# A change to a kernel

A Trainium2 kernel in Tile for eight cores. Each change is traced through the code before it is run; then its result is given, and at the end why.

## The inputs

From the reference program:

~~~python
kernel_name = 'mk_seq_preln_d1_jaxref_r4_fee550'
~~~

The reference program's inputs, by name, type and shape, before any split over the cores:

~~~text
L0_attn_x: bfloat16 [8, 1024, 256]
L0_attn_Wq: bfloat16 [256, 128]
L0_attn_Wk: bfloat16 [256, 128]
L0_attn_Wv: bfloat16 [256, 256]
L0_attn_Wg: bfloat16 [256, 256]
L0_attn_Wgk1: bfloat16 [256, 16]
L0_attn_Wgk2: bfloat16 [16, 128]
L0_attn_bgk2: bfloat16 [128]
L0_attn_Wout: bfloat16 [256, 256]
L0_attn_rms_w: bfloat16 [64]
L0_ffn_ln1_w: bfloat16 [256]
L0_ffn_ln2_w: bfloat16 [256]
L0_ffn_wq: bfloat16 [256, 256]
L0_ffn_wk: bfloat16 [256, 256]
L0_ffn_wv: bfloat16 [256, 256]
L0_ffn_wo: bfloat16 [256, 256]
L0_ffn_gate_w: bfloat16 [8, 256]
L0_ffn_w1: bfloat16 [8, 512, 256]
L0_ffn_w2: bfloat16 [8, 256, 512]
L0_ffn_w3: bfloat16 [8, 512, 256]
~~~

## The kernel

This version passes the check below.

~~~python
import concourse.bass as bass
import concourse.tile as tile
from concourse import mybir
from concourse.masks import make_identity
F32 = mybir.dt.float32
FR = mybir.dt.float32r
BF = mybir.dt.bfloat16
F16 = mybir.dt.float16
I32 = mybir.dt.int32
U8 = mybir.dt.uint8
ACT = mybir.ActivationFunctionType
ALU = mybir.AluOpType
AX = mybir.AxisListType
GROUP = [list(range(8))]
EPS = 1e-5
NT, NB, BQ = 8, 4, 256
CAP = 128
SQRT_MAGIC = 532487669 - (1 << 31)
RSQRT_MAGIC = 0x5F3759DF
WM = 3072
def input_shard_spec():
    c = ("core_a", "core_b", "hbm")
    return {
        "L0_attn_x": (c, None, None),
        "L0_ffn_w1": (c, None, None),
        "L0_ffn_w2": (c, None, None),
        "L0_ffn_w3": (c, None, None),
    }
def kernel(tc, ins, outs):
    nc = tc.nc
    I = {k.replace("L0_", ""): v for k, v in ins.items()}
    out = outs[0]
    V, S, G, T = nc.vector, nc.scalar, nc.gpsimd, nc.tensor
    from contextlib import ExitStack
    with ExitStack() as es:
        cp = es.enter_context(tc.sbuf_pool(name="const", bufs=1))
        bp = es.enter_context(tc.sbuf_pool(name="big", bufs=1))
        pro = ExitStack()
        ps0 = pro.enter_context(tc.psum_pool(name="ps0", bufs=1))
        mmp = [ps0, 2]
        def sc(dt=F32):
            return ps0.tile([128, 512] if dt == F32 else [128, 1024], dt, name="sc", bufs=6)
        def mm(dt=F32):
            return mmp[0].tile([128, 512] if dt == F32 else [128, 1024], dt, name="mm", bufs=mmp[1])
        es2 = ExitStack()
        gp = es2.enter_context(tc.sbuf_pool(name="gla", bufs=1))
        wp = es2.enter_context(tc.sbuf_pool(name="gwork", bufs=2))
        xt = bp.tile([128, NT, 256], BF, name="xt")
        xv = I["attn_x"][:, :, :].rearrange("o (c p) d -> p (o c) d", p=128)
        for c in range(0, NT, 2):
            (nc.sync if c % 4 == 0 else nc.scalar).dma_start(xt[:, c:c + 2, :], xv[:, c:c + 2, :])
        def load(name, shape, src, eng=nc.sync, dt=BF, pool=cp):
            t = pool.tile(shape, dt, name=name)
            eng.dma_start(t[:], src)
            return t
        wqk = cp.tile([128, 2, 256], BF, name="wqk")
        nc.sync.dma_start(wqk[:, :, 0:128], I["attn_Wq"][:, :].rearrange("(c p) n -> p c n", p=128))
        nc.sync.dma_start(wqk[:, :, 128:256], I["attn_Wk"][:, :].rearrange("(c p) n -> p c n", p=128))
        wg1 = load("wg1", [128, 2, 16], I["attn_Wgk1"][:, :].rearrange("(c p) n -> p c n", p=128), G)
        wg2 = load("wg2", [16, 128], I["attn_Wgk2"][:, :], G)
        bgk = load("bgk", [128, 1], I["attn_bgk2"].rearrange("(p o) -> p o", o=1), G)
        wvg = cp.tile([128, 2, 512], BF, name="wvg")
        nc.sync.dma_start(wvg[:, :, 0:256], I["attn_Wv"][:, :].rearrange("(c p) n -> p c n", p=128))
        nc.sync.dma_start(wvg[:, :, 256:512], I["attn_Wg"][:, :].rearrange("(c p) n -> p c n", p=128))
        l1w = load("l1w", [128, 2], I["ffn_ln1_w"].rearrange("(c p) -> p c", p=128), G)
        l2w = load("l2w", [128, 2], I["ffn_ln2_w"].rearrange("(c p) -> p c", p=128), G)
        nat = {n: load("n" + n, [128, 2, 256], I["ffn_" + n][:, :].rearrange("(c p) n -> p c n", p=128)) for n in ("wq", "wk", "wv", "wo")}
        w1n = load("w1n", [128, 4, 256], I["ffn_w1"][:, :, :].rearrange("o (c p) h -> p (o c) h", p=128), nc.sync, pool=gp)
        w3n = load("w3n", [128, 4, 256], I["ffn_w3"][:, :, :].rearrange("o (c p) h -> p (o c) h", p=128), nc.sync, pool=gp)
        w2n = load("w2n", [128, 2, 512], I["ffn_w2"][:, :, :].rearrange("o (c p) i -> p (o c) i", p=128), nc.sync, pool=gp)
        wo1 = load("wo1", [128, 2, 256], I["attn_Wout"][:, :].rearrange("(c p) n -> p c n", p=128))
        rw = cp.tile([128, 2], BF, name="rw")
        rmsw = I["attn_rms_w"].rearrange("(p o) -> p o", o=1)
        for h in range(2):
            nc.sync.dma_start(rw[64 * h:64 * h + 64, 0:1], rmsw)
        gwr = load("gwr", [8, 256], I["ffn_gate_w"][:, :], nc.sync)
        idb = cp.tile([128, 128], BF, name="idb")
        make_identity(nc, idb[:])
        idh = cp.tile([128, 128], F16, name="idh")
        G.tensor_copy(idh[:], idb[:])
        iota1 = cp.tile([128, CAP], F16, name="iota1")
        G.iota(iota1[:], pattern=[[1, CAP]], base=1, channel_multiplier=0, allow_small_or_imprecise_dtypes=True)
        onesq = cp.tile([128, 128], F16, name="onesq")
        G.memset(onesq[:], 1.0)
        upto = cp.tile([128, 128], F16, name="upto")
        G.affine_select(out=upto[:], in_=onesq[:], compare_op=ALU.is_ge, fill=0.0, base=0, pattern=[[1, 128]], channel_multiplier=-1)
        def block_mask(name, width, blk_p, blk_f, val):
            m = cp.tile([128, width], BF, name=name)
            G.memset(m[:], val)
            n = width // blk_f
            G.affine_select(out=m[:], in_=m[:], compare_op=ALU.is_ge, fill=0.0, base=0, pattern=[[-blk_p, n], [0, blk_f]], channel_multiplier=1)
            G.affine_select(out=m[:], in_=m[:], compare_op=ALU.is_ge, fill=0.0, base=blk_p - 1, pattern=[[blk_p, n], [0, blk_f]], channel_multiplier=-1)
            return m
        keep = gp.tile([128, 512], F32, name="keep")
        G.memset(keep[:], 1.0)
        G.memset(keep[:].rearrange("p (c t) -> p c t", t=128)[:, :, 0:1], 0.0)
        ktil = [gp.tile([128, 4, 4, 128], BF, name=f"ktil{i}") for i in range(2)]
        for i in range(2):
            V.memset(ktil[i][:].rearrange("p a b c -> p (a b c)").bitcast(F32), 0.0)
        bm64 = block_mask("bm64", 256, 32, 64, 1.0)
        bm16 = block_mask("bm16", 128, 16, 16, 12.25 / 512)
        onesel = cp.tile([128, 4], F32, name="onesel")
        G.memset(onesel[:], 1.0)
        for op_base, mul in ((-16, 1), (16, -1)):
            G.affine_select(out=onesel[:], in_=onesel[:], compare_op=ALU.is_ge, fill=0.0, base=op_base, pattern=[[-32 * mul, 4]], channel_multiplier=mul)
        onec = cp.tile([128, 1], F32, name="onec")
        V.reduce_sum(onec[:], onesel[:], axis=AX.X)
        bgf = cp.tile([128, 1], F32, name="bgf")
        V.tensor_copy(bgf[:], bgk[:])
        l1f = cp.tile([128, 2], F32, name="l1f")
        V.tensor_copy(l1f[:], l1w[:])
        l1q = cp.tile([128, 2], F32, name="l1q")
        V.tensor_scalar(l1q[:], l1w[:], 0.25, None, op0=ALU.mult)
        l2f = cp.tile([128, 2], F32, name="l2f")
        V.tensor_copy(l2f[:], l2w[:])
        rwf = cp.tile([128, 1], F32, name="rwf")
        V.tensor_scalar(rwf[:], rw[:, 0:1], 0.5, None, op0=ALU.mult)
        wqP = cp.tile([128, 2, 16, 32], F16, name="wqP")
        wkP = cp.tile([128, 2, 16, 32], F16, name="wkP")
        wkv = cp.tile([128, 2, 512], F16, name="wkv")
        wq2 = cp.tile([128, 2, 256], F16, name="wq2")
        woT = cp.tile([128, 2, 256], F16, name="woT")
        G.memset(wqP[:], 0.0)
        G.memset(wkP[:], 0.0)
        nmp = [cp.tile([128, 16, 32], BF, name=f"nmp{i}") for i in range(2)]
        for a in nmp:
            G.memset(a[:], 0.0)
        Va = bp.tile([128, NT, 16, 17], F16, name="Va")
        G.memset(Va[:].rearrange("p a b c -> p (a b) c")[:, :, 16:17], 1.0)
        def rsqrt(dst, src, n):
            y = wp.tile([128, n], F32, name=f"rs_y{n}")
            t = wp.tile([128, n], F32, name=f"rs_t{n}")
            V.tensor_scalar(y[:].bitcast(I32), src.bitcast(I32), -0.5, float(RSQRT_MAGIC), op0=ALU.mult, op1=ALU.add)
            for it in range(2):
                V.scalar_tensor_tensor(t[:], y[:], -0.5, y[:], op0=ALU.mult, op1=ALU.mult)
                V.tensor_tensor(t[:], t[:], src, op=ALU.mult)
                V.scalar_tensor_tensor(dst if it == 1 else y[:], t[:], 1.5, y[:], op0=ALU.add, op1=ALU.mult)
        def transpose_many(dst, srcs, ident, dt, copy, tile_fn=None):
            t = (tile_fn or sc)(dt)[:].rearrange("p (n t) -> p n t", t=128)
            n = len(srcs)
            for i, s in enumerate(srcs):
                T.transpose(t[:, i, :], s, ident[:])
            copy(dst, t[:, 0:n, :])
        def ln_stats(src, mv, cs):
            for c in cs:
                st = wp.tile([128, 6], F32, name="bnst")
                V.bn_stats(st[:], src[:, c, :])
                V.bn_aggr(mv[:, c, :], st[:])
        mv = cp.tile([128, NT, 2], F32, name="mv1")
        ve = cp.tile([128, NT], F32, name="ve1")
        rs1 = cp.tile([128, NT], F32, name="rs1")
        nm1 = cp.tile([128, NT], F32, name="nm1")
        y1 = gp.tile([128, NT, 256], F16, name="y1")
        yT = gp.tile([128, 2, 1024], F16, name="yT")
        qT = gp.tile([128, 1024], F16, name="qT")
        kT = gp.tile([128, 1024], F16, name="kT")
        z1 = gp.tile([16, 1024], F16, name="z1")
        zb = gp.tile([128, 1024], F32, name="zb")
        az = gp.tile([128, 1024], F32, name="az")
        vg = gp.tile([128, NT, 512], F16, name="vg")
        for hf in range(2):
            cs = range(4 * hf, 4 * hf + 4)
            h4 = slice(4 * hf, 4 * hf + 4)
            sl = slice(512 * hf, 512 * hf + 512)
            ln_stats(xt, mv, cs)
            V.tensor_scalar(ve[:, h4], mv[:, h4, 1], EPS, None, op0=ALU.add)
            rsqrt(rs1[:, h4], ve[:, h4], 4)
            V.scalar_tensor_tensor(nm1[:, h4], mv[:, h4, 0], -1.0, rs1[:, h4], op0=ALU.mult, op1=ALU.mult)
            for c in cs:
                V.tensor_scalar(y1[:, c, :], xt[:, c, :], rs1[:, c:c + 1], nm1[:, c:c + 1], op0=ALU.mult, op1=ALU.add)
            for k in range(2):
                transpose_many(yT[:, k, sl].rearrange("p (c t) -> p c t", t=128), [y1[:, c, 128 * k:128 * k + 128] for c in cs], idh, F16, S.copy)
            p = sc()
            for k in range(2):
                T.matmul(p[0:16, :], lhsT=wg1[:, k, :], rhs=yT[:, k, sl], start=(k == 0), stop=(k == 1))
            S.copy(z1[:, sl], p[0:16, :])
            p = sc()
            T.matmul(p[:], lhsT=wg2[:, :], rhs=z1[:, sl], start=True, stop=True)
            S.activation(zb[:, sl], p[:], ACT.Identity, bias=bgf[:, 0:1])
            S.activation(az[:, sl], zb[:, sl], ACT.Abs)
            V.tensor_scalar(zb[:, sl], zb[:, sl], 0.0, -48.0, op0=ALU.min, op1=ALU.max)
        S.activation(az[:], az[:], ACT.Exp, scale=-1.0)
        S.activation(az[:], az[:], ACT.Ln, bias=1.0)
        for hf in range(2):
            sl = slice(512 * hf, 512 * hf + 512)
            for dst, w in ((kT, wqk[:, :, 128:256]), (qT, wqk[:, :, 0:128])):
                p = sc()
                for k in range(2):
                    T.matmul(p[:], lhsT=w[:, k, :], rhs=yT[:, k, sl], start=(k == 0), stop=(k == 1))
                V.tensor_copy(dst[:, sl], p[:])
        for hf in range(2):
            sl = slice(512 * hf, 512 * hf + 512)
            V.tensor_tensor(zb[:, sl], zb[:, sl], az[:, sl], op=ALU.subtract)
            V.tensor_tensor_scan(az[:, sl], keep[:], zb[:, sl], 0.0, op0=ALU.mult, op1=ALU.add)
        for c in range(NT):
            p = sc()
            for k in range(2):
                T.matmul(p[:], lhsT=yT[:, k, 128 * c:128 * c + 128], rhs=wvg[:, k, :], start=(k == 0), stop=(k == 1))
            S.copy(vg[:, c, :], p[:])
        v, gg = vg[:, :, 0:256], vg[:, :, 256:512]
        x1 = bp.tile([128, NT, 256], F32, name="x1")
        ynT = bp.tile([128, 2, 1024], F16, name="ynT")
        KT = bp.tile([128, 4, 1024], FR, name="KT")
        ktm = zb[:, 0:512].bitcast(BF).rearrange("p (c d) -> p c d", d=256)
        mv2 = cp.tile([128, NT, 2], F32, name="mv2")
        vv = cp.tile([128, 2, 8], F32, name="vv")
        rr = cp.tile([128, 2, 8], F32, name="rr")
        nn = cp.tile([128, 2, 8], F32, name="nn")
        rs2 = cp.tile([128, NT], F32, name="rs2")
        nm2 = cp.tile([128, NT], F32, name="nm2")
        Mw = cp.tile([128, 2, 256], BF, name="Mw")
        GL = []
        for hf in range(2):
            sl = slice(512 * hf, 512 * hf + 512)
            G3 = az[:, sl].rearrange("p (c t) -> p c t", t=128)
            G32 = az[:, sl].rearrange("p (u t) -> p u t", t=32)
            k3 = kT[:, sl].rearrange("p (c t) -> p c t", t=128)
            qtil = gp.tile([128, 512], BF, name="qtil", bufs=2)
            qhat = gp.tile([128, 512], FR, name="qhat", bufs=2)
            khat = gp.tile([128, 512], BF, name="khat", bufs=2)
            khT = gp.tile([128, 4, 128], BF, name="khT", bufs=2)
            dec = gp.tile([128, 4], F32, name="dec", bufs=2)
            def arg():
                return gp.tile([128, 512], F32, name="ar", bufs=3)
            def exb():
                return gp.tile([128, 512], BF, name="exb", bufs=3)
            a = arg()
            G.tensor_tensor(a[:].rearrange("p (c t) -> p c t", t=128), G3[:, :, 127:128].to_broadcast([128, 4, 128]), G3, op=ALU.subtract)
            x = exb()
            S.activation(x[:], a[:], ACT.Exp, scale=1.0 / 16)
            V.tensor_tensor(khat[:], x[:], kT[:, sl], op=ALU.mult)
            S.activation(dec[:], G3[:, :, 127], ACT.Exp, scale=1.0 / 16)
            transpose_many(khT[:], [khat[:, 128 * c:128 * c + 128] for c in range(4)], idb, BF, S.copy)
            for i in range(4):
                w = 32 * i + 32
                a = arg()[:].rearrange("p (c t) -> p c t", t=128)[:, :, 0:w]
                (G if i == 3 else V).tensor_tensor(a, G3[:, :, 32 * i + 15:32 * i + 16].to_broadcast([128, 4, w]), G3[:, :, 0:w], op=ALU.subtract)
                x = exb()[:].rearrange("p (c t) -> p c t", t=128)[:, :, 0:w]
                S.activation(x, a, ACT.Exp, scale=1.0 / 16)
                V.tensor_tensor(ktil[hf][:, :, i, 0:w], x, k3[:, :, 0:w], op=ALU.mult)
            a = arg()
            V.tensor_tensor(a[:].rearrange("p (u t) -> p u t", t=32), G32, G32[:, :, 15:16].to_broadcast([128, 16, 32]), op=ALU.subtract)
            x = exb()
            S.activation(x[:], a[:], ACT.Exp, scale=1.0 / 16)
            V.tensor_tensor(qtil[:], x[:], qT[:, sl], op=ALU.mult)
            x = exb()
            S.activation(x[:], az[:, sl], ACT.Exp, scale=1.0 / 16)
            V.tensor_tensor(qhat[:], x[:], qT[:, sl], op=ALU.mult)
            A = gp.tile([128, 4, 4, 128], F16, name="A", bufs=2)
            st = [sc() for _ in range(4)]
            for c in range(4):
                for i in range(4):
                    for h in range(4):
                        T.matmul(st[h][:, 128 * c + 32 * i:128 * c + 32 * i + 32], lhsT=ktil[hf][32 * h:32 * h + 32, c, i, :], rhs=qtil[32 * h:32 * h + 32, 128 * c + 32 * i:128 * c + 32 * i + 32], start=True, stop=True)
            for h in range(4):
                (S.copy if h % 2 else V.tensor_copy)(A[:, h], st[h][:].rearrange("p (c t) -> p c t", t=128))
                G.affine_select(out=A[:, h], in_=A[:, h], compare_op=ALU.is_ge, fill=0.0, base=0, pattern=[[0, 4], [1, 128]], channel_multiplier=-1)
            GL.append((qhat, khT, dec, A))
            h4 = slice(4 * hf, 4 * hf + 4)
            tg = gp.tile([128, 4, 256], F16, name="tg")
            S.activation(tg[:], gg[:, h4, :], ACT.Tanh, scale=0.5)
            G.tensor_tensor(tg[:], tg[:], gg[:, h4, :], op=ALU.mult)
            G.tensor_tensor(gg[:, h4, :], tg[:], gg[:, h4, :], op=ALU.add)
        for n in ("wk", "wv", "wq", "wo"):
            for ic in range(2):
                t = mm(BF)
                for oc in range(2):
                    T.transpose(t[:, 128 * oc:128 * oc + 128], nat[n][:, oc, 128 * ic:128 * ic + 128], idb[:])
                tv = t[:, 0:256]
                if n == "wq":
                    S.activation(wq2[:, ic, :], tv, ACT.Copy, scale=l1q[:, ic:ic + 1])
                    G.tensor_copy(wqP[:, ic, :, 0:16], wq2[:, ic, :].rearrange("p (h d) -> p h d", d=16))
                elif n == "wk":
                    S.activation(wkv[:, ic, 0:256], tv, ACT.Copy, scale=l1f[:, ic:ic + 1])
                    G.tensor_copy(wkP[:, ic, :, 0:16], wkv[:, ic, 0:256].rearrange("p (h d) -> p h d", d=16))
                elif n == "wv":
                    S.activation(wkv[:, ic, 256:512], tv, ACT.Copy, scale=l1f[:, ic:ic + 1])
                else:
                    S.copy(woT[:, ic, :], tv)
        gT = cp.tile([128, 2, 8], F16, name="gT")
        t = mm(BF)
        for k in range(2):
            T.transpose(t[:, 8 * k:8 * k + 8], gwr[:, 128 * k:128 * k + 128], idb[0:8, 0:8])
        for k in range(2):
            V.tensor_scalar(gT[:, k, :], t[:, 8 * k:8 * k + 8], l2f[:, k:k + 1], None, op0=ALU.mult)
        wo1s = cp.tile([128, 2, 256], F16, name="wo1s")
        G.tensor_scalar(wo1s[:], wo1[:], rwf[:, 0:1], None, op0=ALU.mult)
        state = [None]
        wmine = bp.tile([128, WM], F16, name="wmine")
        def half(hf):
            sl = slice(512 * hf, 512 * hf + 512)
            h4 = slice(4 * hf, 4 * hf + 4)
            qhat, khT, dec, A = GL[hf]
            oss = gp.tile([128, 16], F32, name="oss", bufs=2)
            ors = gp.tile([128, 16], F32, name="ors", bufs=2)
            og = gp.tile([128, 4, 256], F16, name="og", bufs=2)
            yn = y1[:, h4, :]
            os_ = []
            for cp_ in range(2):
                u = sc()
                um = wp.tile([128, 2, 256], F32, name="um")
                for q in range(2):
                    c = 4 * hf + 2 * cp_ + q
                    T.matmul(u[:, 256 * q:256 * q + 256], lhsT=khT[:, 2 * cp_ + q, :], rhs=v[:, c, :], start=True, stop=True)
                V.tensor_tensor(um[:], u[:].rearrange("p (a b) -> p a b", a=2), bm64[:].unsqueeze(1).to_broadcast([128, 2, 256]), op=ALU.mult)
                o = sc()
                os_.append(o)
                for q in range(2):
                    cc_ = 2 * cp_ + q
                    c = 4 * hf + cc_
                    for h in range(4):
                        T.matmul(o[:, 256 * q + 64 * h:256 * q + 64 * h + 64], lhsT=A[:, h, cc_, :], rhs=v[:, c, 64 * h:64 * h + 64], start=(h == 0), stop=(c == 0 and h == 3))
                    if c > 0:
                        T.matmul(o[:, 256 * q:256 * q + 256], lhsT=qhat[:, 128 * cc_:128 * cc_ + 128], rhs=state[0][:], start=False, stop=True)
                    if c < NT - 1:
                        Sn = wp.tile([128, 256], FR, name="Sf")
                        if c == 0:
                            V.tensor_copy(Sn[:], um[:, q, :])
                        else:
                            V.scalar_tensor_tensor(Sn[:], state[0][:].bitcast(F32), dec[:, cc_:cc_ + 1], um[:, q, :], op0=ALU.mult, op1=ALU.add)
                        state[0] = Sn
                sq = wp.tile([128, 512], F32, name="sq", bufs=1)
                S.activation(sq[:], o[:], ACT.Square)
                V.reduce_sum(oss[:, 8 * cp_:8 * cp_ + 8], sq[:].rearrange("p (h d) -> p h d", d=64), axis=AX.X)
            yield
            V.tensor_scalar(oss[:], oss[:], 1.0 / 64.0, EPS, op0=ALU.mult, op1=ALU.add)
            rsqrt(ors[:], oss[:], 16)
            for cp_ in range(2):
                V.tensor_tensor(og[:, 2 * cp_:2 * cp_ + 2, :].rearrange("p c (h d) -> p (c h) d", d=64), os_[cp_][:].rearrange("p (h d) -> p h d", d=64), ors[:, 8 * cp_:8 * cp_ + 8].unsqueeze(2).to_broadcast([128, 8, 64]), op=ALU.mult)
                c2 = slice(4 * hf + 2 * cp_, 4 * hf + 2 * cp_ + 2)
                V.tensor_tensor(og[:, 2 * cp_:2 * cp_ + 2, :], og[:, 2 * cp_:2 * cp_ + 2, :], gg[:, c2, :], op=ALU.mult)
            yield
            for cp_ in range(2):
                c2 = slice(4 * hf + 2 * cp_, 4 * hf + 2 * cp_ + 2)
                oT = wp.tile([128, 4, 128], F16, name="oT")
                transpose_many(oT[:], [og[:, 2 * cp_ + q, 128 * k:128 * k + 128] for q in range(2) for k in range(2)], idh, F16, S.copy)
                p = sc()
                for q in range(2):
                    for k in range(2):
                        T.matmul(p[:, 256 * q:256 * q + 256], lhsT=oT[:, 2 * q + k, :], rhs=wo1s[:, k, :], start=(k == 0), stop=(k == 1))
                V.tensor_tensor(x1[:, c2, :], p[:].rearrange("p (a b) -> p a b", a=2), xt[:, c2, :], op=ALU.add)
                ln_stats(x1, mv2, [4 * hf + 2 * cp_, 4 * hf + 2 * cp_ + 1])
            yield
            V.tensor_scalar(vv[:, hf, 0:4], mv2[:, h4, 1], EPS, None, op0=ALU.add)
            V.tensor_scalar(vv[:, hf, 4:8], mv2[:, h4, 1], 1.0 + EPS, EPS * EPS, op0=ALU.mult, op1=ALU.add)
            rsqrt(rr[:, hf, :], vv[:, hf, :], 8)
            V.scalar_tensor_tensor(nn[:, hf, 4:8], mv2[:, h4, 0], -1.0, rr[:, hf, 4:8], op0=ALU.mult, op1=ALU.mult)
            for cc_ in range(4):
                V.tensor_scalar(yn[:, cc_, :], x1[:, 4 * hf + cc_, :], rr[:, hf, 4 + cc_:5 + cc_], nn[:, hf, 4 + cc_:5 + cc_], op0=ALU.mult, op1=ALU.add)
            V.tensor_copy(rs2[:, h4], rr[:, hf, 0:4])
            V.scalar_tensor_tensor(nm2[:, h4], mv2[:, h4, 0], -1.0, rr[:, hf, 0:4], op0=ALU.mult, op1=ALU.mult)
            for k in range(2):
                transpose_many(ynT[:, k, sl].rearrange("p (c t) -> p c t", t=128), [yn[:, c, 128 * k:128 * k + 128] for c in range(4)], idh, F16, S.copy)
            yield
            if hf == 0:
                for wi, wn in ((0, w1n), (1, w3n)):
                    for hc in range(2):
                        t = mm(BF)
                        for ic in range(4):
                            T.transpose(t[:, 128 * ic:128 * ic + 128], wn[:, ic, 128 * hc:128 * hc + 128], idb[:])
                        S.activation(wmine[:, wi * 1024 + hc * 512:wi * 1024 + hc * 512 + 512], t[:, 0:512], ACT.Copy, scale=l2f[:, hc:hc + 1])
                for half in range(2):
                    t = mm(BF)
                    for ii in range(2):
                        for hc in range(2):
                            ic = 2 * half + ii
                            T.transpose(t[:, 128 * (2 * ii + hc):128 * (2 * ii + hc) + 128], w2n[:, hc, 128 * ic:128 * ic + 128], idb[:])
                    S.activation(wmine[:, 2048 + 512 * half:2048 + 512 * half + 512], t[:, 0:512], ACT.Copy, scale=0.5)
            for g in range(4):
                p = sc()
                for k in range(2):
                    T.matmul(p[:], lhsT=wkP[:, k, 4 * g:4 * g + 4, :].rearrange("p h d -> p (h d)"), rhs=ynT[:, k, sl], start=(k == 0), stop=(k == 1))
                if hf == 0 or g % 2 == 0:
                    S.activation(KT[:, g, sl], p[:], ACT.Identity, bias=onec[:, 0:1])
                else:
                    V.tensor_scalar(KT[:, g, sl], p[:], onec[:, 0:1], None, op0=ALU.add)
            for cc_ in range(4):
                c = 4 * hf + cc_
                p = sc()
                w0 = 0 if hf == 0 else 256
                for k in range(2):
                    T.matmul(p[:, w0:512], lhsT=ynT[:, k, 128 * c:128 * c + 128], rhs=wkv[:, k, w0:512], start=(k == 0), stop=(k == 1))
                if hf == 0:
                    S.copy(ktm[:, c, :], p[:, 0:256])
                V.tensor_copy(Va[:, c, :, 0:16], p[:, 256:512].rearrange("p (h d) -> p h d", d=16))
            if hf == 0:
                Gm = cp.tile([128, 2, 128], BF, name="Gm")
                for f in range(2):
                    p = sc()
                    for c in range(4):
                        T.matmul(p[:, 0:128], lhsT=ktm[:, c, 128 * f:128 * f + 128], rhs=ktm[:, c, 128 * f:128 * f + 128], start=(c == 0), stop=(c == 3))
                    V.tensor_tensor(Gm[:, f, :], p[:, 0:128], bm16[:], op=ALU.mult)
                for k in range(2):
                    p = sc()
                    for f in range(2):
                        T.matmul(p[:, 128 * f:128 * f + 128], lhsT=nat["wq"][:, f, 128 * k:128 * k + 128], rhs=Gm[:, f, :], start=True, stop=True)
                    V.tensor_scalar(Mw[:, k, :], p[:, 0:256], l1q[:, k:k + 1], None, op0=ALU.mult)
        hs = [half(0), half(1)]
        for n in (0, 1, 0, 0, 1, 0, 1, 0, 1, 1):
            next(hs[n], None)
        wall = bp.tile([128, 8, WM], F16, name="wall")
        with tc.collective(replica_groups=GROUP, shared_outs=[wall[:]], sems=1) as cc:
            (recv,) = cc.sems
            cc.remote_dma_broadcast_einops(wall[:], wmine[:], remote_sem=recv, repeat="R p f -> S p R f")
            cc.wait_inc(recv, 16, acquire=[wall[:]])
        es2.close()
        pro.close()
        ps1 = es.enter_context(tc.psum_pool(name="ps1", bufs=1))
        mmp[:] = [ps1, 3]
        ap = es.enter_context(tc.sbuf_pool(name="att", bufs=1, reuse_waits="tile"))
        wp = es.enter_context(tc.sbuf_pool(name="work", bufs=2, reuse_waits="tile"))
        slots = cp.tile([128, NB, 2, 8], F32, name="slots")
        rza = cp.tile([128, NB, 4, 8], F32, name="rza")
        def wide():
            return ps1.tile([128, 1024], F32, name="st", bufs=2)
        def row_max(QT):
            for c in range(2):
                mx = wp.tile([128, 16], F32, name="s2")
                for h in range(16):
                    g, j = h // 4, h % 4
                    p = wide()
                    for n in range(2):
                        T.matmul(p[:, 512 * n:512 * n + 512], lhsT=QT[32 * j:32 * j + 32, g, 128 * c:128 * c + 128], rhs=KT[32 * j:32 * j + 32, g, 512 * n:512 * n + 512], start=True, stop=True)
                    V.reduce_max(mx[:, h:h + 1], p[:], axis=AX.X)
                V.tensor_scalar(nmp[c][:, :, 16], mx[:], -1.0, None, op0=ALU.mult)
        def queries(b, QT):
            for c in range(2):
                t0 = BQ * b + 128 * c
                p = mm()
                for k in range(2):
                    T.matmul(p[:, 0:256], lhsT=ynT[:, k, t0:t0 + 128], rhs=wq2[:, k, :], start=(k == 0), stop=(k == 1))
                for k in range(2):
                    T.matmul(p[:, 256:512], lhsT=ynT[:, k, t0:t0 + 128], rhs=Mw[:, k, :], start=(k == 0), stop=(k == 1))
                qs = wp.tile([128, 256], BF, name="qs")
                V.tensor_copy(qs[:], p[:, 0:256])
                pr = wp.tile([128, 256], F32, name="pr")
                V.tensor_tensor(pr[:], p[:, 256:512], qs[:], op=ALU.mult)
                s2 = wp.tile([128, 16], F32, name="s2")
                V.reduce_sum(s2[:], pr[:].rearrange("p (h d) -> p h d", d=16), axis=AX.X)
                V.tensor_scalar(s2[:], s2[:], 1e-30, None, op0=ALU.max)
                V.tensor_scalar(s2[:].bitcast(I32), s2[:].bitcast(I32), 0.5, float(SQRT_MAGIC), op0=ALU.mult, op1=ALU.add)
                V.tensor_copy(nmp[c][:, :, 16], s2[:])
                yield
            for _ in range(2):
                yield
            yield from shifted(b, QT)
        def shifted(b, QT):
            for g in range(4):
                p = mm()
                for k in range(2):
                    T.matmul(p[:, 0:256], lhsT=wqP[:, k, 4 * g:4 * g + 4, :].rearrange("p h d -> p (h d)"), rhs=ynT[:, k, BQ * b:BQ * b + BQ], start=(k == 0), stop=False)
                for c in range(2):
                    T.matmul(p[:, 128 * c:128 * c + 128], lhsT=nmp[c][:, 4 * g:4 * g + 4, :].rearrange("p h d -> p (h d)"), rhs=idb[:], start=False, stop=(c == 1))
                V.tensor_copy(QT[:, g, :], p[:, 0:256])
                yield
        def scores(half, g, kp, QT):
            st = wide()
            for kk in range(2):
                for jj in range(2):
                    j, k0 = 2 * half + jj, 128 * (2 * kp + kk)
                    T.matmul(st[:, 512 * jj + 256 * kk:512 * jj + 256 * kk + 256], lhsT=KT[32 * j:32 * j + 32, g, k0:k0 + 128], rhs=QT[32 * j:32 * j + 32, g, :], start=True, stop=True)
            return st
        def expo(st):
            pt = wp.tile([128, 2, 2, 2, 128], BF, name="P", bufs=6)
            S.activation(pt[:].rearrange("p a b c d -> p (a b c d)"), st[:], ACT.Exp)
            return pt
        pvs = {}
        def values(half, b, g, kp, pt, at):
            if kp == 0 and half == 0:
                pvs[0] = ps1.tile([128, 512], F32, name="pv", bufs=1)
            pvv = pvs[0][:, 0:136].rearrange("p (q h d) -> p q h d", q=2, h=4)
            for jj in range(2):
                j = 2 * half + jj
                for kk in range(2):
                    for qt in range(2):
                        T.matmul(pvv[:, qt, j, :], lhsT=pt[:, jj, kk, qt, :], rhs=Va[:, 2 * kp + kk, 4 * g + j, :],
                                 start=(j == 0 and kp == 0 and kk == 0 and qt == 0), stop=(j == 3 and kp == 3 and kk == 1 and qt == 1))
            if kp == 3 and half:
                rz = rza[:, b, g, :].rearrange("p (q h) -> p q h", q=2)
                V.reciprocal(rz, pvv[:, :, :, 16])
                V.tensor_tensor(at[:, :, 64 * g:64 * g + 64].rearrange("p q (h d) -> p q h d", d=16), pvv[:, :, :, 0:16], rz.unsqueeze(3).to_broadcast([128, 2, 4, 16]), op=ALU.mult)
        def route(b, at, o, every=False):
            hT = wp.tile([128, 2, BQ], F16, name="hT")
            res = wp.tile([128, 2, 256], F32, name="res")
            we = wp.tile([128, 2, 8], F32, name="we")
            hh = wp.tile([128, 2, 256], F32, name="hh", bufs=1)
            hn = wp.tile([128, 2, 256], F16, name="hn")
            l2 = wp.tile([128, 2, 256], F32, name="l2", bufs=1)
            b2 = slice(2 * b, 2 * b + 2)
            for c in (2 * b, 2 * b + 1):
                G.tensor_scalar(l2[:, c - 2 * b, :], x1[:, c, :], rs2[:, c:c + 1], nm2[:, c:c + 1], op0=ALU.mult, op1=ALU.add)
            aT = wp.tile([128, 4, 128], F16, name="aT")
            transpose_many(aT[:], [at[:, qt, 128 * k:128 * k + 128] for qt in range(2) for k in range(2)], idh, F16, V.tensor_copy, mm)
            yield
            p = mm()
            for qt in range(2):
                for k in range(2):
                    T.matmul(p[:, 256 * qt:256 * qt + 256], lhsT=aT[:, 2 * qt + k, :], rhs=woT[:, k, :], start=(k == 0), stop=(k == 1))
            V.tensor_tensor(hh[:].rearrange("p a b -> p (a b)"), p[:], l2[:].rearrange("p a b -> p (a b)"), op=ALU.add)
            mvh = wp.tile([128, 2, 2], F32, name="mvh")
            ms = wp.tile([128, 2], F32, name="ms")
            ln_stats(hh, mvh, range(2))
            V.tensor_tensor(ms[:], mvh[:, :, 0], mvh[:, :, 0], op=ALU.mult)
            V.scalar_tensor_tensor(ms[:], mvh[:, :, 1], EPS, ms[:], op0=ALU.add, op1=ALU.add)
            r3 = wp.tile([128, 2], F32, name="r3")
            rsqrt(r3[:], ms[:], 2)
            for qt in range(2):
                V.tensor_scalar(hn[:, qt, :], hh[:, qt, :], r3[:, qt:qt + 1], None, op0=ALU.mult)
            G.tensor_tensor(res[:], hh[:], x1[:, b2, :], op=ALU.add)
            for _ in range(6):
                yield
            transpose_many(hT[:].rearrange("p k (q t) -> p (k q) t", t=128), [hn[:, qt, 128 * k:128 * k + 128] for k in range(2) for qt in range(2)], idh, F16, V.tensor_copy, mm)
            yield
            p = mm()
            for qt in range(2):
                for k in range(2):
                    T.matmul(p[:, 8 * qt:8 * qt + 8], lhsT=hT[:, k, 128 * qt:128 * qt + 128], rhs=gT[:, k, :], start=(k == 0), stop=(k == 1))
            lg = wp.tile([128, 2, 8], F32, name="lg")
            V.tensor_copy(lg[:].rearrange("p a b -> p (a b)"), p[:, 0:16])
            m8 = wp.tile([128, 2, 8], F32, name="m8")
            ex = wp.tile([128, 2, 8], F32, name="ex")
            sel = wp.tile([128, 2, 8], F16, name="sel")
            sw = wp.tile([128, 2], F32, name="sw")
            for qt in range(2):
                V.max(m8[:, qt, :], lg[:, qt, :])
            V.tensor_tensor(ex[:], lg[:], m8[:, :, 0:1].to_broadcast([128, 2, 8]), op=ALU.subtract)
            V.tensor_tensor(sel[:], lg[:], m8[:, :, 1:2].to_broadcast([128, 2, 8]), op=ALU.is_ge)
            yield
            yield
            S.activation(ex[:], ex[:], ACT.Exp)
            V.tensor_tensor(ex[:], ex[:], sel[:], op=ALU.mult)
            V.reduce_sum(sw[:], ex[:], axis=AX.X)
            V.reciprocal(sw[:], sw[:])
            V.tensor_tensor(we[:], ex[:], sw[:].unsqueeze(2).to_broadcast([128, 2, 8]), op=ALU.mult)
            yield
            if every:
                o.append((b, hT, we, res))
                return
            p = mm()
            for qt in range(2):
                T.matmul(p[:, 8 * qt:8 * qt + 8], lhsT=upto[:], rhs=sel[:, qt, :], start=True, stop=(qt == 0))
                if qt:
                    T.matmul(p[:, 8:16], lhsT=onesq[:], rhs=sel[:, 0, :], start=False, stop=True)
            slot = slots[:, b]
            V.tensor_tensor(slot, p[:, 0:16].rearrange("p (q e) -> p q e", q=2), sel[:], op=ALU.mult)
            oh = wp.tile([128, 2, 8, CAP], F16, name="oh", bufs=1)
            weh = wp.tile([128, 2, 8], F16, name="weh")
            for e in range(8):
                for qt in range(2):
                    V.tensor_scalar(oh[:, qt, e], iota1[:], slot[:, qt, e:e + 1], None, op0=ALU.is_equal)
            V.tensor_copy(weh[:], we[:])
            for _ in range(4):
                yield
            xg = wp.tile([128, 2, 8, CAP], F16, name="xg")
            ws = wp.tile([128, 8, 2, 128], F16, name="ws")
            for e4 in range(2):
                for k in range(2):
                    p = mm()
                    for qt in range(2):
                        T.matmul(p[:], lhsT=hn[:, qt, 128 * k:128 * k + 128], rhs=oh[:, qt, 4 * e4:4 * e4 + 4].rearrange("p e c -> p (e c)"), start=(qt == 0), stop=(qt == 1))
                    V.tensor_copy(xg[:, k, 4 * e4:4 * e4 + 4].rearrange("p e c -> p (e c)"), p[:])
                    yield
                if e4 == 0:
                    p = mm()
                    for e in range(8):
                        for qt in range(2):
                            T.matmul(p[:, e:e + 1], lhsT=oh[:, qt, e], rhs=weh[:, qt, e:e + 1], start=(qt == 0), stop=(qt == 1))
                    wsl = wp.tile([128, 8], F32, name="wsl")
                    V.tensor_copy(wsl[:], p[:, 0:8])
                    o.append((b, xg, ws, wsl, res))
                    yield
            for e4 in range(2):
                t = mm(F16)[:].rearrange("p (e q t) -> p e q t", e=4, q=2)
                for e in range(4):
                    for qt in range(2):
                        T.transpose(t[:, e, qt, :], oh[:, qt, 4 * e4 + e], idh[:])
                V.tensor_copy(ws[:, 4 * e4:4 * e4 + 4], t)
                yield
        def experts(b, xg, ws, wsl, res):
            hids, ys = [], []
            def second():
                e, hid = hids.pop(0)
                p = mm()
                for ic in range(4):
                    T.matmul(p[:, 0:256], lhsT=hid[:, ic, :], rhs=wall[:, e, 2048 + 256 * ic:2048 + 256 * ic + 256], start=(ic == 0), stop=(ic == 3))
                yb = wp.tile([128, 256], BF, name="yb", bufs=10)
                V.tensor_scalar(yb[:], p[:, 0:256], wsl[:, e:e + 1], None, op0=ALU.mult)
                ys.append((e, yb))
            for e in range(8):
                if end[0]:
                    w = wide()
                    pp = w[:, 0:512], w[:, 512:1024]
                else:
                    pp = mm()[:], mm()[:]
                for wi in range(2):
                    for ic in range(4):
                        for k in range(2):
                            o0 = wi * 1024 + k * 512 + ic * 128
                            T.matmul(pp[wi][:, 128 * ic:128 * ic + 128], lhsT=wall[:, e, o0:o0 + 128], rhs=xg[:, k, e], start=(k == 0), stop=(k == 1))
                    if wi == 0:
                        yield
                        th = wp.tile([128, 512], F16, name="th")
                        S.activation(th[:], pp[0], ACT.Tanh, scale=0.5)
                ua = wp.tile([128, 512], F32, name="ua")
                V.scalar_tensor_tensor(ua[:], th[:], 1.0, pp[0], op0=ALU.add, op1=ALU.mult)
                hid = wp.tile([128, 4, CAP], BF, name="hid", bufs=4)
                V.tensor_tensor(hid[:].rearrange("p a b -> p (a b)"), ua[:], pp[1], op=ALU.mult)
                yield
                hids.append((e, hid))
                if len(hids) > 2:
                    second()
                    yield
            while hids:
                second()
                yield
            ob = wp.tile([128, 2, 256], BF, name="ob")
            for qt in range(2):
                p = mm()
                for e, yb in ys:
                    T.matmul(p[:, 0:256], lhsT=ws[:, e, qt, :], rhs=yb[:], start=(e == 0), stop=(e == 7))
                V.tensor_tensor(ob[:, qt, :], p[:, 0:256], res[:, qt, :], op=ALU.add)
                yield
            store(b, ob)
        def every_expert(b, hT, we, res):
            for e in range(8):
                hids = []
                for ic in range(4):
                    p = mm()
                    for wi in range(2):
                        for k in range(2):
                            o0 = wi * 1024 + k * 512 + ic * 128
                            T.matmul(p[:, 256 * wi:256 * wi + 256], lhsT=wall[:, e, o0:o0 + 128], rhs=hT[:, k, :], start=(k == 0), stop=(k == 1))
                    th = wp.tile([128, 512], F16, name="th")
                    S.activation(th[:, 0:256], p[:, 0:256], ACT.Tanh, scale=0.5)
                    ua = wp.tile([128, 512], F32, name="ua")
                    V.scalar_tensor_tensor(ua[:, 0:256], th[:, 0:256], 1.0, p[:, 0:256], op0=ALU.add, op1=ALU.mult)
                    hid = wp.tile([128, 4, CAP], BF, name="hid", bufs=4)[:].rearrange("p a b -> p (a b)")
                    V.tensor_tensor(hid[:, 0:256], ua[:, 0:256], p[:, 256:512], op=ALU.mult)
                    hids.append(hid)
                for qt in range(2):
                    p = mm()
                    for ic in range(4):
                        T.matmul(p[:, 0:256], lhsT=hids[ic][:, 128 * qt:128 * qt + 128], rhs=wall[:, e, 2048 + 256 * ic:2048 + 256 * ic + 256], start=(ic == 0), stop=(ic == 3))
                    V.scalar_tensor_tensor(res[:, qt, :], p[:, 0:256], we[:, qt, e:e + 1], res[:, qt, :], op0=ALU.mult, op1=ALU.add)
            ob = wp.tile([128, 2, 256], BF, name="ob")
            V.tensor_copy(ob[:], res[:])
            store(b, ob)
        def store(b, ob):
            oall = wp.tile([128, 8, 512], BF, name="oall", bufs=1)
            with tc.collective(replica_groups=GROUP, shared_outs=[oall[:]], sems=1) as cc:
                (recv,) = cc.sems
                cc.remote_dma_broadcast_einops(oall[:], ob[:].rearrange("p a b -> p (a b)"), remote_sem=recv, repeat="R p f -> S p R f")
                cc.wait_inc(recv, 16, acquire=[oall[:]])
            ov_ = out[:, BQ * b:BQ * b + BQ, :].rearrange("r (c p) d -> p r c d", p=128)
            oa = oall[:].rearrange("p r (c d) -> p r c d", c=2)
            for r in range(8):
                nc.sync.dma_start(ov_[:, r], oa[:, r])
        end = [False]
        ready, side, work = [], [], []
        def run(lst):
            while lst:
                try:
                    next(lst[0])
                    return True
                except StopIteration:
                    lst.pop(0)
            return False
        def unit():
            if not work and ready:
                work.append(experts(*ready.pop(0)))
            return run(work)
        with tc.manual_schedule(engines={mybir.EngineType.PE, mybir.EngineType.Activation}):
            def newq():
                return ap.tile([128, 4, BQ], FR, name="QT", bufs=2)
            steps = [(b, g, kp) for b in range(NB) for g in range(4) for kp in range(4)]
            QTs, ats = {0: newq()}, {}
            for _ in queries(0, QTs[0]):
                pass
            st = [scores(half, 0, 0, QTs[0]) for half in range(2)]
            for n, (b, g, kp) in enumerate(steps):
                i = 4 * g + kp
                if i == 0:
                    ats[b] = wp.tile([128, 2, 256], F16, name="at")
                if i == 3 and b < NB - 1:
                    QTs[b + 1] = newq()
                    side.append(queries(b + 1, QTs[b + 1]))
                nxt = steps[n + 1] if n + 1 < len(steps) else None
                for half in range(2):
                    pt = expo(st[half])
                    run(side)
                    unit()
                    if nxt:
                        st[half] = scores(half, nxt[1], nxt[2], QTs[nxt[0]])
                    values(half, b, g, kp, pt, ats[b])
                if i == 15:
                    side.append(route(b, ats[b], ready))
            end[0] = True
            while side or ready or work:
                run(side)
                unit()
        rzf = rza[:].rearrange("p a b c -> p (a b c)")
        slf = slots[:].rearrange("p a b c -> p (a b c)")
        ok = cp.tile([128, 128], F32, name="ok")
        ok2 = cp.tile([128, 128], F32, name="ok2")
        okc = cp.tile([128, 2], F32, name="okc")
        okb = cp.tile([128, 2], BF, name="okb")
        okall = cp.tile([128, 8, 2], BF, name="okall")
        oksum = cp.tile([1, 1], F32, name="oksum")
        bad = cp.tile([1, 1], I32, name="bad")
        oneb = cp.tile([128, 1], BF, name="oneb")
        V.memset(oneb[:], 1.0)
        V.tensor_scalar(ok[:], rzf, 1e-33, None, op0=ALU.is_ge)
        V.scalar_tensor_tensor(ok2[:], rzf, 1e30, ok[:], op0=ALU.is_le, op1=ALU.mult)
        V.tensor_reduce(okc[:, 0:1], ok2[:], axis=AX.X, op=ALU.min)
        V.tensor_scalar(ok[:, 0:64], slf, float(CAP), None, op0=ALU.is_le)
        V.tensor_reduce(okc[:, 1:2], ok[:, 0:64], axis=AX.X, op=ALU.min)
        V.tensor_copy(okb[:], okc[:])
        with tc.collective(replica_groups=GROUP, shared_outs=[okall[:]], sems=1) as cc:
            (recv,) = cc.sems
            cc.remote_dma_broadcast_einops(okall[:], okb[:], remote_sem=recv, repeat="R p f -> S p R f")
            cc.wait_inc(recv, 16, acquire=[okall[:]])
        p = mm()
        T.matmul(p[0:1, 0:16], lhsT=oneb[:], rhs=okall[:].rearrange("p r f -> p (r f)"), start=True, stop=True)
        V.reduce_sum(oksum[:], p[0:1, 0:16], axis=AX.X)
        V.tensor_scalar(bad[:], oksum[:], 2047.5, None, op0=ALU.is_lt)
        rv = nc.values_load(bad[0:1, 0:1], min_val=0, max_val=1)
        with tc.If(rv > 0):
            for b in range(NB):
                QT = ap.tile([128, 4, BQ], FR, name="QT", bufs=2)
                for c in range(2):
                    V.memset(nmp[c][:], 0.0)
                for _ in shifted(b, QT):
                    pass
                row_max(QT)
                QT = ap.tile([128, 4, BQ], FR, name="QT", bufs=2)
                for _ in shifted(b, QT):
                    pass
                at = wp.tile([128, 2, 256], F16, name="at")
                for g in range(4):
                    for kp in range(4):
                        for half in range(2):
                            values(half, b, g, kp, expo(scores(half, g, kp, QT)), at)
                done = []
                for _ in route(b, at, done, every=True):
                    pass
                every_expert(*done[0])
~~~

## The check

Each version is built for the chip and then run in the instruction-level simulator with its race detector on. The run must end, and the outputs must be finite and agree with the reference within bounds. A version can fail by a data race, a semaphore race, a deadlock, NaN or inf, wrong values, a read of memory that it has not written, or a refusal by the build. The simulator fills memory that was never written with NaN and refuses most reads of bytes that still belong to an earlier tile. Tile gives a tile its slot at its first write; tiles of one tag take their slots in the order in which the code first writes them, while other ready work may be reordered; a deadlock over slots is found when the kernel is built.

## Change 1, to the kernel above

~~~diff
--- before.py
+++ after.py
@@ -455,26 +455,23 @@
                 yield
         def scores(half, g, kp, QT):
             st = wide()
-            for kk in range(2):
-                for jj in range(2):
-                    j, k0 = 2 * half + jj, 128 * (2 * kp + kk)
-                    T.matmul(st[:, 512 * jj + 256 * kk:512 * jj + 256 * kk + 256], lhsT=KT[32 * j:32 * j + 32, g, k0:k0 + 128], rhs=QT[32 * j:32 * j + 32, g, :], start=True, stop=True)
+            k0 = 128 * (2 * kp + half)
+            for j in (0, 2, 1, 3):
+                T.matmul(st[:, 256 * j:256 * j + 256], lhsT=KT[32 * j:32 * j + 32, g, k0:k0 + 128], rhs=QT[32 * j:32 * j + 32, g, :], start=True, stop=True)
             return st
         def expo(st):
-            pt = wp.tile([128, 2, 2, 2, 128], BF, name="P", bufs=6)
-            S.activation(pt[:].rearrange("p a b c d -> p (a b c d)"), st[:], ACT.Exp)
+            pt = wp.tile([128, 4, 2, 128], BF, name="P", bufs=6)
+            S.activation(pt[:].rearrange("p a b c -> p (a b c)"), st[:], ACT.Exp)
             return pt
         pvs = {}
         def values(half, b, g, kp, pt, at):
             if kp == 0 and half == 0:
                 pvs[0] = ps1.tile([128, 512], F32, name="pv", bufs=1)
             pvv = pvs[0][:, 0:136].rearrange("p (q h d) -> p q h d", q=2, h=4)
-            for jj in range(2):
-                j = 2 * half + jj
-                for kk in range(2):
-                    for qt in range(2):
-                        T.matmul(pvv[:, qt, j, :], lhsT=pt[:, jj, kk, qt, :], rhs=Va[:, 2 * kp + kk, 4 * g + j, :],
-                                 start=(j == 0 and kp == 0 and kk == 0 and qt == 0), stop=(j == 3 and kp == 3 and kk == 1 and qt == 1))
+            kt = 2 * kp + half
+            for j in range(4):
+                for qt in range(2):
+                    T.matmul(pvv[:, qt, j, :], lhsT=pt[:, j, qt, :], rhs=Va[:, kt, 4 * g + j, :], start=(kt == 0 and j == 0 and qt == 0), stop=(kt == NT - 1 and j == 3 and qt == 1))
             if kp == 3 and half:
                 rz = rza[:, b, g, :].rearrange("p (q h) -> p q h", q=2)
                 V.reciprocal(rz, pvv[:, :, :, 16])
@@ -580,18 +577,17 @@
             hids, ys = [], []
             def second():
                 e, hid = hids.pop(0)
-                p = mm()
+                p = ps1.tile([128, 512], F32, name="pv", bufs=1) if end[0] else mm()
                 for ic in range(4):
                     T.matmul(p[:, 0:256], lhsT=hid[:, ic, :], rhs=wall[:, e, 2048 + 256 * ic:2048 + 256 * ic + 256], start=(ic == 0), stop=(ic == 3))
                 yb = wp.tile([128, 256], BF, name="yb", bufs=10)
-                V.tensor_scalar(yb[:], p[:, 0:256], wsl[:, e:e + 1], None, op0=ALU.mult)
+                if end[0]:
+                    S.activation(yb[:], p[:, 0:256], ACT.Copy, scale=wsl[:, e:e + 1])
+                else:
+                    V.tensor_scalar(yb[:], p[:, 0:256], wsl[:, e:e + 1], None, op0=ALU.mult)
                 ys.append((e, yb))
             for e in range(8):
-                if end[0]:
-                    w = wide()
-                    pp = w[:, 0:512], w[:, 512:1024]
-                else:
-                    pp = mm()[:], mm()[:]
+                pp = (wide() if end[0] else mm())[:, 0:512], mm()[:]
                 for wi in range(2):
                     for ic in range(4):
                         for k in range(2):
~~~

### Trace

1. The diff, hunk by hunk.
 - `scores`: one `wide()` tile now holds all four heads of a group for one 128-key chunk. The key offset becomes `128 * (2 * kp + half)`, and head j goes to columns 256j..256j+255, issued as 0, 2, 1, 3.
 - `expo`: the `P` tile has shape `[128, 4, 2, 128]`, still 1024 BF elements, with 6 slots.
 - `values`: loops over j and qt for one `kt = 2 * kp + half`. The start and stop conditions on tag `pv` are restated.
 - `second`: after `end[0]`, its PSUM tile comes from tag `pv` (1 slot), and the scaling moves from VectorE to ScalarE.
 - `experts`: after `end[0]`, `pp` is half of a `wide()` tile plus one `mm()`; before that it is two `mm()` as earlier.

2. PSUM budget. `wide` is 1024 fp32 = 4096 bytes = 2 banks, times 2 slots = 4 banks. `mm` takes 3 and `pv` takes 1. The total is 8 of 8, unchanged.

3. Layout from `scores` to `values`. `st` column 256j + 128qt + q holds head j, query q of tile qt. `expo` copies the flat order into `pt[:, j, qt, :]`, and 256j + 128qt + q is the flat index there too. `Va[:, kt, 4 * g + j, :]` uses the same chunk as `k0 = 128 * kt`. First trip: kp 0, half 0 gives kt 0. Middle: kp 2, half 0 gives kt 4. Last: kp 3, half 1 gives kt 7, keys 896..1023. All eight chunks are covered once, so the softmax sums have the right terms.

4. Accumulation in `pv`. Could a head lose its sum? `start` is true only at kt 0, j 0, qt 0, the first matmul into the new tile. It clears the written bits of the whole bank, and the remaining seven slices (17 columns each) find clear bits and overwrite. For kt 1..7 they add. `stop` falls on kt 7, j 3, qt 1, before `V.reciprocal`, which runs at kp 3 with half 1. The tile is taken at kp 0, half 0. The sums hold.

5. Do the `start=True` matmuls in `scores` damage one another's data? j = 1 clears bits in the bank holding j = 0, but only bits. Each column range gets exactly one matmul, so nothing adds later. The data would survive if the writes were ordered.

6. Banks and row tiles of `scores`. `lhsT=KT[32 * j:32 * j + 32, ...]` and the matching `rhs` start at partition 32j, so head j runs in row tile j with K = 32. Columns 0..511 are the first bank and 512..1023 the second:
 - j 0: row tile 0, first bank
 - j 2: row tile 2, second bank
 - j 1: row tile 1, first bank
 - j 3: row tile 3, second bank
 Output partitions are 0..127 each time, so all four quadrants are written.

7. Are j 0 and j 1 kept apart by anything? In the former code the bank was chosen by `512 * jj` and j was `2 * half + jj`, so a bank of one tile saw only one row tile; the two kk matmuls into it shared row tile j. Now each bank receives two row tiles. The Trainium skill's PSUM page states that different row tiles cannot access one bank at the same time, that software must synchronise them, and that two such writes into one bank × quadrant raise `PSUM_COLLISION`, measured from 4 fp32 columns up. Here each has 256 columns.

8. Does the order `(0, 2, 1, 3)` close it? It puts one matmul of the other bank between. The Trainium skill's TensorE page says matmuls in distinct row groups run concurrently, with starts about 4 ns apart and a span of one matmul duration plus 4 ns per tile. Streaming 256 columns takes about 107 ns at 2.4 GHz. Row tile 2 is distinct from 0 and 1, so it delays j = 1 by only a few nanoseconds while j = 0 is still streaming. In-order completion does not prevent overlapping writes.

9. Does Tile insert a wait? Both writers are TensorE instructions on one tile, and these get queue order only. That suffices except across row tiles that write one bank, which giving each row tile its own PSUM bank avoids. The GLA part follows this with `st[h]`, one `sc()` per head. No semaphore lies between j 0 and j 1. The pair recurs in every `scores` call, starting with the first.

10. `second` after the end. Is `pv` free? The last attention `pv` is read by the VectorE division at b 3, g 3, before `end[0] = True`. Each later `pv` tile taken in `second` is read by one `S.activation` and then released. PE and ScalarE keep code order, and each ScalarE copy follows its own matmuls, so no cycle forms. `ACT.Copy` with a `[128, 1]` F32 SBUF scale already appears as `scale=l1q[:, ic:ic + 1]`; `wsl` is written before `o.append`. The BF output is in SBUF, so the operands are legal.

11. `pp` after the end: `wide()` is free once the last two `st` tiles are read by `expo`. One `mm` is held per expert instead of two before the end, so the pressure on three slots falls. The readers are the tanh, `ua` and `hid` operations, all later in code than the writes.

12. Weighing. Layout, accumulation, tail slots and operands close. What remains is step 7: two unsynchronised row tiles write one bank from the first call of `scores`, and the interleaved order does not separate them. The forecast is a PSUM bank conflict. The residual doubt is whether the detector treats row tiles split by one intervening matmul as overlapping.

Verdict before the run: it fails with a data race (chance of passing: 27 in 100).

### Result

The version failed with a data race.

~~~text
concourse.bass_interp.WorkerRaceCondition: Worker process crashed during simulation: 1 (exit code 1), 2 (exit code 1), 3 (exit code 1), 4 (exit code 1), 5 (exit code 1), 6 (exit code 1), 7 (exit code 1), 8 (exit code 1)
Worker 1 raised bass_rust.PsumBankConflict: PSUM bank conflict (core 0): PE WRITE(st_1136) and the earlier PE WRITE(st_1136) both use PSUM bank 3, partitions 0-31, and nothing orders them: the earlier instruction is PE instruction #768 and engine PE is only synchronized with PE instructions through #743. PSUM collision: two Tensor Engine matmuls from different row tiles (stationary operands at SBUF partitions 0 and 32, tiling mode 32x128) write the same PSUM bank quadrant (partitions 0-127 and 0-127) without ordering. The PE array runs different row tiles of one tiling mode concurrently; on tr [cut]
Prior Instruction I-1137 :  PE Matmult out=[dt.float32@st_1136_set:[[1024, 128], [1, 256]]] in=[dt.float32r@QT_1083_set:[[1024, 32], [1, 256]], dt.float32r@KT_372_set:[[4096, 32], [1, 128]]] start_tensor_calc=True stop_tensor_calc=True tile_size=(32, 128) tile_position=(0, 0)  layer=timed_kernel
Current Instruction I-1139 :  PE Matmult out=[dt.float32@st_1136_set+256:[[1024, 128], [1, 256]]] in=[dt.float32r@QT_1083_set+32768:[[1024, 32], [1, 256]], dt.float32r@KT_372_set+131072:[[4096, 32], [1, 128]]] start_tensor_calc=True stop_tensor_calc=True tile_size=(32, 128) tile_position=(32, 0)  layer=timed_kernel
Prior Instruction Traceback:
File "kernel.py", line 675, in kernel
st = [scores(half, 0, 0, QTs[0]) for half in range(2)]
File "kernel.py", line 460, in scores
T.matmul(st[:, 256 * j:256 * j + 256], lhsT=KT[32 * j:32 * j + 32, g, k0:k0 + 128], rhs=QT[32 * j:32 * j + 32, g, :], start=True, stop=True)
~~~

## Why change 1 failed

Another version passed the same check. Against the failing version:

~~~diff
--- before.py
+++ after.py
@@ -455,23 +455,26 @@
                 yield
         def scores(half, g, kp, QT):
             st = wide()
-            k0 = 128 * (2 * kp + half)
-            for j in (0, 2, 1, 3):
-                T.matmul(st[:, 256 * j:256 * j + 256], lhsT=KT[32 * j:32 * j + 32, g, k0:k0 + 128], rhs=QT[32 * j:32 * j + 32, g, :], start=True, stop=True)
+            for kk in range(2):
+                for jj in range(2):
+                    j, k0 = 2 * half + jj, 128 * (2 * kp + kk)
+                    T.matmul(st[:, 512 * jj + 256 * kk:512 * jj + 256 * kk + 256], lhsT=KT[32 * j:32 * j + 32, g, k0:k0 + 128], rhs=QT[32 * j:32 * j + 32, g, :], start=True, stop=True)
             return st
         def expo(st):
-            pt = wp.tile([128, 4, 2, 128], BF, name="P", bufs=6)
-            S.activation(pt[:].rearrange("p a b c -> p (a b c)"), st[:], ACT.Exp)
+            pt = wp.tile([128, 2, 2, 2, 128], BF, name="P", bufs=6)
+            S.activation(pt[:].rearrange("p a b c d -> p (a b c d)"), st[:], ACT.Exp)
             return pt
         pvs = {}
         def values(half, b, g, kp, pt, at):
             if kp == 0 and half == 0:
                 pvs[0] = ps1.tile([128, 512], F32, name="pv", bufs=1)
             pvv = pvs[0][:, 0:136].rearrange("p (q h d) -> p q h d", q=2, h=4)
-            kt = 2 * kp + half
-            for j in range(4):
-                for qt in range(2):
-                    T.matmul(pvv[:, qt, j, :], lhsT=pt[:, j, qt, :], rhs=Va[:, kt, 4 * g + j, :], start=(kt == 0 and j == 0 and qt == 0), stop=(kt == NT - 1 and j == 3 and qt == 1))
+            for jj in range(2):
+                j = 2 * half + jj
+                for kk in range(2):
+                    for qt in range(2):
+                        T.matmul(pvv[:, qt, j, :], lhsT=pt[:, jj, kk, qt, :], rhs=Va[:, 2 * kp + kk, 4 * g + j, :],
+                                 start=(j == 0 and kp == 0 and kk == 0 and qt == 0), stop=(j == 3 and kp == 3 and kk == 1 and qt == 1))
             if kp == 3 and half:
                 rz = rza[:, b, g, :].rearrange("p (q h) -> p q h", q=2)
                 V.reciprocal(rz, pvv[:, :, :, 16])
~~~

The message names I-1137 and I-1139, both writing `st_1136` in bank 3: the first has tile position (0, 0) and output columns from 0, the second (32, 0) and columns from 256. These are j = 0 and j = 1 of the first `scores` call.

The changed line `T.matmul(st[:, 256 * j:256 * j + 256], ...)` puts heads 0 and 1 in columns 0..511, one 2 KiB bank, while `KT[32 * j:32 * j + 32, ...]` makes head j run in row tile j. Both write all 128 partitions. The order `(0, 2, 1, 3)` adds no wait; the message says PE is synchronised only through #743, before #768.

The deciding rule, in the Trainium skill's PSUM page and in the message: different row tiles may not write one bank × quadrant at once, and software must order them. Queue order does not.

The repair restores `512 * jj + 256 * kk` with `j = 2 * half + jj`, so each bank of a tile takes one head, hence one row tile. That, in `scores`, is the cure; `expo` and `values` only follow the layout.

A chip would be harmed: the PSUM page reports error 1004 for such writes at four or more fp32 columns per matmul, and here each has 256.

The trace in hindsight. The forecast was right, for the reported cause. Steps 6 to 9 decided it: the row-tile and bank table, the 32-row tiles that run concurrently, and the missing wait between j 0 and j 1, which the message confirms with bank 3 and tile positions (0, 0) and (32, 0). Recomputed: 8 PSUM banks, kt 0 to 7, 1024 elements per `P` tile and about 107 ns for 256 columns all hold. The result settles the doubt of step 12: one intervening matmul does not order the pair. The tail of steps 10 and 11 keeps its changed lines in the passing version, so the check accepted them. No step rested on left-out lines.

To carry over. When a change repacks outputs of matmuls whose operands start at different 32-partition offsets, list row tile and PSUM bank for each matmul: two row tiles of one tiling mode in one bank × quadrant need a real wait or an explicit drain between them, and interleaving another bank's matmul is none.
